# A change to a kernel

A Trainium2 kernel in raw Bass. Each change is traced through the code before it is run; then its result is given, and at the end why.

## The inputs

From the reference program:

~~~python
kernel_name = 'mk_cond_seq_d1_seqx_r4_96e6b1'
~~~

The reference program's inputs, by name, type and shape:

~~~text
x: float32 [8, 512, 256]
cond_1024: float32 [8, 256]
L0_cond_Wc: float32 [256, 1536]
L0_cond_bc: float32 [1536]
L0_cond_Wq: float32 [256, 256]
L0_cond_bq: float32 [256]
L0_cond_Wk: float32 [256, 256]
L0_cond_bk: float32 [256]
L0_cond_Wv: float32 [256, 256]
L0_cond_bv: float32 [256]
L0_cond_Wo: float32 [256, 256]
L0_cond_bo: float32 [256]
L0_cond_W1: float32 [256, 1024]
L0_cond_b1: float32 [1024]
L0_cond_W2: float32 [1024, 256]
L0_cond_b2: float32 [256]
~~~

## The kernel

This version passes the check below. Parts that the changes do not touch are left out, as marked.

~~~python
from contextlib import ExitStack
import concourse.bass as bass
from concourse import mybir
F32 = mybir.dt.float32
F32R = mybir.dt.float32r
BF16 = mybir.dt.bfloat16
ALU = mybir.AluOpType
ACT = mybir.ActivationFunctionType
AXX = mybir.AxisListType.X
NB, S, H = 8, 512, 256
NH, DH = 16, 16
MLP = 4 * H
P = 128
KC = H // P
TT = S // P
JT = MLP // P
NSLOT = 6
STACKED = 2 * NSLOT * 16
PART_SLOTS = (((0, 3, 5), (1, 4), (2,)), ((2, 4, 5), (1, 3), (0,)))
MROW = NSLOT * DH
KROWS = MROW + 2
G = 4
NG = NH // G
STEPS = NG * TT
EPS = 1e-5
ORDER = (0, 2, 1, 3)
PART_HOMES = {1: ("xn2", "xd", "yc"), 2: ("xa", "z", "xn2")}
QK_BANKS = (4, 5, 2, 3)
DOWN_BANK = 2
MOD_BANKS = (1, 6, 7)
C_STEADY = ((0,) * STEPS, (1, 1) + (3,) * (STEPS - 4) + (4, 3))
REST_STEADY = 0, (1, 1), 0, (0, 1, 0, 1), (0, 1, 0, 1), (1, 1, 1), (3, 3, 2, 2, 0, 0, 0, 0)
C_FIRST = {
# ... lines 34 to 36 left out
REST_FIRST = {
# ... lines 38 to 41 left out
ROW_ENDS = {0: (4, 8, 12, 16), 1: (8, 12, 16)}
BLOCKS = NH * TT
def row_ends(b):
    return ROW_ENDS.get(b, (NH,))
def row_groups(b):
    return len(row_ends(b))
def group_heads(b, g):
    return row_ends(b)[g - 1] if g else 0, row_ends(b)[g]
def rows_before(b, g):
    return sum(row_groups(n) for n in range(b)) + g
def group_blocks(b, g):
    return TT * row_ends(b)[g]
def max_column(b, h):
    first = next(group_heads(b, g)[0] for g in range(row_groups(b)) if h < group_heads(b, g)[1])
    return first + h
def c_blocks(i):
    return C_FIRST.get(i, C_STEADY)
def rest_blocks(i):
    return REST_FIRST.get(i, REST_STEADY)
TURN_BEHIND = {BLOCKS * b + group_blocks(b, g) + 1: (b, g) for b in ROW_ENDS for g in range(row_groups(b))}
SPLIT_BEHIND = {BLOCKS * b + group_blocks(b, g) - 1: (b, g) for b in range(NB) for g in range(row_groups(b))}
def score_banks():
    taken, order, bank_of, before = {}, 0, {}, {}
    def take(what, banks):
        nonlocal order
        bank = min(banks, key=lambda n: taken.get(n, (-1,))[0])
        bank_of[what], before[what] = bank, taken[bank][1] if bank in taken else None
        taken[bank] = order, what
        order += 1
    block = 0
    def blocks(count, banks, turn_banks=(6, 7)):
        nonlocal block
        for _ in range(count):
            take(block, banks)
            if block in TURN_BEHIND:
                take(TURN_BEHIND[block], turn_banks)
            block += 1
# ... lines 79 to 102 left out
WO_FIRST, WO_BANKS, WO_FIRST_BANKS = 2, (4, 5), (5, 7)
BANK_OF, BEFORE, AHEAD_OF_WO = score_banks()
def rows_behind():
    step_of, block = {}, 0
    for i in range(-1, NB - 1):
        if i >= 0:
            old, new = c_blocks(i)
            for s in range(STEPS):
                for _ in range(old[s] + new[s]):
                    step_of[block] = i, s
                    block += 1
        first, turn, mid, qk, v, up, down = rest_blocks(i)
        block += first + sum(map(sum, (turn, (mid,), qk, v, up, down)))
    return {step_of[q]: what for q, what in TURN_BEHIND.items() if q in step_of}
ROWS_BEHIND = rows_behind()
IDLE_START, IDLE_ATTENTION = (10, 2, 3, 6), (0, 0)
WO_AT, TURN_AT = 2, 6
LAST_TURN_AT, LAST_UP_AT = 4, 7
LAST_NORM_AT = 5
LAST_UP_BANKS, LAST_LEAD = (6, 7, 0, 1), 4
LAST_ROWS, LAST_TILE_BANK = (slice(0, 2), slice(2, 3), slice(3, 4)), 4
HB, HR = 2, 3
SH1, SC1, G1, SH2, SC2, G2 = range(6)
def dit_block(nc, x, c, Wc, bc, Wq, bq, Wk, bk, Wv, bv, Wo, bo, W1, b1, W2, b2, out,
              c6_scr, y_scr, r_scr):
    with ExitStack() as ctx:
        def sb(name, shape, dt=F32):
            return ctx.enter_context(nc.sbuf_tensor(name, shape, dt))
        def sem(name):
            return ctx.enter_context(nc.semaphore(name))
        ps = ctx.enter_context(nc.psum_tensor("ps", [P, 8, 512], F32))
        wqkvo = [sb(f"wqkvo_{n}", [P, 4, KC, H], F32R) for n in ("hi", "lo")]
# ... lines 135 to 142 left out
        ident = sb("ident", [P, P])
        few = sb("few", [P, 5 * TT + 2])
        mhalf, warm = few[:, 0:TT], few[:, 5 * TT:]
        mod = sb("mod", [P, 12, NB])
# ... lines 147 to 155 left out
        zh = [sb(f"zh{n}", [P, KC, S], F32R) for n in (1, 2)]
        zl = [sb(f"zl{n}", [P, KC, S], F32R) for n in (1, 2)]
        qst = [sb(f"qst{n}", [P, NH, S], BF16) for n in (0, 1)]
        kst = [sb(f"kst{n}", [P, NH, S], BF16) for n in (0, 1)]
        stage = qst[1][:].rearrange("p h s -> p (h s)").bitcast(F32).rearrange("p (n f) -> p n f", n=2)
# ... lines 161 to 177 left out
        def part_of(b, n, part):
            if b not in PART_HOMES:
                return parts[:, ORDER[n], part, :]
            home, slot = divmod(3 * n + part, 4)
            home = {"xa": xa, "xn2": xn[1], "xd": xd, "yc": yc, "z": z1}[PART_HOMES[b][home]]
            return home[:].rearrange("p n f -> p (n f)").bitcast(BF16)[:, slot * S:(slot + 1) * S]
# ... lines 184 to 196 left out
        hl = sb("hl", [P, HR, S], F32R)
        osb = xn[1]
        c_loaded, bc_loaded, bias_loaded = sem("c_loaded"), sem("bc_loaded"), sem("bias_loaded")
        wc_loaded = [sem("wc_loaded_first"), sem("wc_loaded_rest")]
        wqkvo_loaded, wmlp_loaded = [sem(f"wqkvo_loaded_{n}") for n in ("qk", "vo")], [sem(f"wmlp_loaded_{n}") for n in (1, 2)]
        row_biases_loaded, low_split, ones_set = sem("row_biases_loaded"), sem("low_split"), sem("ones_set")
        w_split, vo_split, mlp_split = sem("w_split"), sem("vo_split"), sem("mlp_split")
        c6_written, warm_set = sem("c6_written"), sem("warm_set")
        const_set, ident_set, krows_set = sem("const_set"), sem("ident_set"), sem("krows_set")
        krows_copied = sem("krows_copied")
        c_turned, c_exp, silu_done = sem("c_turned"), sem("c_exp"), sem("silu_done")
        c6_done, c6_added, mod_turned, mod_set = sem("c6_done"), sem("c6_added"), sem("mod_turned"), sem("mod_set")
        bias_turned, bias_set = sem("bias_turned"), sem("bias_set")
        xa_loaded, xb_loaded = sem("xa_loaded"), sem("xb_loaded")
        xd_loaded = sem("xd_loaded")
        ga_loaded = sem("ga_loaded")
        gm_loaded = sem("gm_loaded")
        stat_done = [sem(f"stat_done{n}") for n in (1, 2)]
        rstd_done = [sem(f"rstd_done{n}") for n in (1, 2)]
        xn_done = [sem(f"xn_done{n}") for n in (1, 2)]
        tp_done = [sem(f"tp_done{n}") for n in (1, 2)]
        z_done = [sem(f"z_done{n}") for n in (1, 2)]
        zh_done = [sem(f"zh_done{n}") for n in (1, 2)]
# ... lines 220 to 266 left out
        def schedule(step, engine):
            for i in range(-2, NB + 1):
                step(i, i % 2)
        def runs(i, lag):
            return not isinstance(i, int) or 0 <= i + lag < NB
        def later(i, lag, n):
            return not isinstance(i, int) or i + lag >= n
        def final(b):
            return isinstance(b, int) and b == NB - 1
        def z_of(n, b):
            return rb if n == 1 and final(b) else z[n]
        def zh_of(n, b):
            return zh[0] if final(b) else zh[n]
        def zl_of(n, b):
            return zl[0] if final(b) else zl[n]
        def xn_of(n, b):
            if n == 0 and at(b, 1):
                return x1
            return xd if n == 1 and final(b) else xn[n]
        def x1_of(b):
            return xa if final(b) else x1
        def at(b, n):
            return isinstance(b, int) and b == n
        def relieved(n, b):
            return n == 0 and (at(b, 0) or at(b, 1) or at(b, 2)) or n == 1 and final(b)
        def spared(b):
            return at(b, 1) or at(b, 2)
        def up_banks(b):
            return LAST_UP_BANKS if isinstance(b, int) and b >= NB - 2 else (4, 5)
        def early(i):
            return isinstance(i, int) and i < 0
        block = ctx.enter_context(nc.Block())
        @block.sync
        def _(sp):
# ... lines 301 to 306 left out
            def qkvo_weights(n, w, loaded):
                sp.dma_start(stage[:, 0, n * 512:(n + 1) * 512].rearrange("p (c f) -> p c f", c=KC),
                             w.rearrange("(c p) f -> p c f", p=P)).then_inc(loaded, 16)
# ... lines 310 to 326 left out
            def modulation_rows():
                sp.wait_ge(c6_added, 2)
                sp.dma_start(c6_scr[:], stage[0:NB, 1, 256:256 + 6 * H]).then_inc(c6_written, 16)
            def step(i, par):
                def load_maxima(b, g):
                    first, last = group_heads(b, g)
                    sp.wait_ge(mrow_done, rows_before(b, g) + 1)
                    for n in range(2):
                        sp.dma_start(qst[b % 2][MROW + n:MROW + n + 1, first:last, :], mrow[n * (last - first):(n + 1) * (last - first), :])\
                            .then_inc(m_loaded, 16)
# ... lines 337 to 375 left out
                elif runs(i, 0):
# ... lines 377 to 383 left out
                    for n in range(2):
                        sp.wait_ge(y_written[n], 32 * i + 32)
                    sp.dma_start(den, y_scr[:, DH, :].rearrange("h (a s) -> h a s", s=NH * S // P)).then_inc(den_loaded, 16)
                    sp.wait_ge(xg_done, i + 1)
                    for k in range(KC):
                        sp.dma_start(yc[:, k, :], y_scr[8 * k:8 * k + 8, 0:DH, :]).then_inc(yc_loaded, 16)
                def fill_stack(b, n, which=(0, 1, 2)):
                    j = ORDER[n]
                    w, m = divmod(j, KC)
                    stack = (qst, kst)[w][par]
                    for part in which:
                        sp.wait_ge((part_h, part_m, part_l)[part], 4 * b + n + 1)
                        for slot in PART_SLOTS[w][part]:
                            sp.dma_start(stack[slot:MROW:NSLOT, 8 * m:8 * m + 8, :], part_of(b, n, part)).then_inc(stack_loaded[m], 16)
                if early(i) and later(i, 2, 1):
                    sp.wait_ge(c6_written, 16)
                    sp.wait_ge(mod_turned, 2)
                    sp.wait_ge(bias_turned, 1)
                    sp.wait_ge(w_split, 2)
                    sp.wait_ge(vo_split, 2)
                if i == -1:
                    fill_stack(1, 0)
                    fill_stack(1, 2)
                    load_maxima(0, 0)
                    sp.wait_ge(low_split, 4)
                    sp.wait_ge(krows_set, 1)
                    sp.dma_start(kst[1][MROW:KROWS, :, :], kst[0][MROW:KROWS, :, :]).then_inc(krows_copied, 16)
                    fill_stack(1, 1)
                    load_maxima(0, 1)
                    fill_stack(1, 3)
                elif runs(i, 2):
                    if i == 0:
                        load_maxima(1, 0)
                    fill_stack(i + 2, 0, (0,) if i == 0 else (0, 1, 2))
                    if i != 0:
                        fill_stack(i + 2, 1)
                if runs(i, 0) and not final(i):
                    sp.wait_ge(rec_done, i + 1)
                    sp.dma_start(r_scr.rearrange("h (a s) -> (h a) s", s=NH * S // P), rec).then_inc(r_written, 16)
                if runs(i, 2) and i > 0:
                    fill_stack(i + 2, 2, (0,))
                elif i == 0:
                    fill_stack(i + 2, 0, (1, 2))
                if runs(i, 0) and not final(i):
                    sp.wait_ge(r_written, 16 * i + 16)
                    for k in range(KC):
                        sp.dma_start(rb[:, k, :], r_scr[8 * k:8 * k + 8].unsqueeze(1).broadcast_to([8, DH, S])).then_inc(rb_loaded, 16)
                if runs(i, 2) and i > 0:
                    fill_stack(i + 2, 2, (1, 2))
# ... lines 433 to 452 left out
            sp.wait_ge(out_written, 16 * NB + 32)
        @block.gpsimd
        def _(pool):
            pool.memset(ident[:], 0.0).then_inc(ident_set, 1)
            pool.wait_ge(ident_set, 1)
            pool.affine_select(out=ident[:], in_=ident[:], compare_op=ALU.not_equal, fill=1.0, base=0,
                               pattern=[[-1, P]], channel_multiplier=1).then_inc(ident_set, 1)
            pool.memset(warm[:], 0.0).then_inc(warm_set, 1)
            pool.memset(mhalf[:], -0.5).then_inc(const_set, 1)
            pool.wait_ge(const_set, 1)
            def mlp_weights(n):
                pool.wait_ge(mlp_split, n + 1)
                for f in (slice(0, 1024), slice(1024, 2048)):
                    pool.tensor_tensor(w_mlp_low[n][:, f], mlp_stage[:, 2048 * n:][:, f], w_mlp_high[n][:, f].bitcast(F32), ALU.subtract)\
                        .then_inc(low_split, 1)
            def value_weights():
                w = slice(2, 4)
                pool.wait_ge(vo_split, 1)
                pool.tensor_tensor(wqkvo[1][:, w].rearrange("p n c f -> p (n c f)"), stage[:, 0, 1024:2048],
                                   wqkvo[0][:, w].rearrange("p n c f -> p (n c f)").bitcast(F32), ALU.subtract).then_inc(vo_split, 1)
            def norm(n, b):
                pool.wait_ge(stat_done[n], 3 * b + 3)
                pool.tensor_tensor(rstd[n][:], vare[n][:], mhalf[:], ALU.pow).then_inc(rstd_done[n], 1)
            def z_lo(n, b):
                pool.wait_ge(zh_done[n], 2 * b + 2)
                pool.wait_ge(z_done[n], 2 * b + 2)
                pool.tensor_tensor(zl[n][:], z[n][:], zh[n][:].bitcast(F32), ALU.subtract).then_inc(zl_done[n], 1)
            def step(i, par):
                if runs(i, -1) and not final(i - 1):
                    norm(1, i - 1)
                if runs(i, 2) and later(i, 2, 2):
                    norm(0, i + 2)
                if early(i) and not later(i, 2, 1):
                    norm(0, 0)
                    value_weights()
                    norm(0, 1)
                def add_b2():
                    pool.wait_ge(gm_loaded, 16 * i)
                    pool.wait_ge(row_biases_loaded, 32)
                    pool.wait_ge(yh_done, i)
                    pool.wait_ge(yl_done, i)
                    pool.tensor_tensor(gbias, gm[:], b2_b[:], ALU.mult).then_inc(gb2_done, 1)
                    pool.wait_ge(gb2_done, i)
                    pool.wait_ge(xn_done[1], i)
                    pool.tensor_tensor(x1_of(i - 1)[:], x1_of(i - 1)[:], gbias.unsqueeze(1).broadcast_to([P, TT, H]),
                                       ALU.add).then_inc(x1g_done, 1)
                if runs(i, -1) and not final(i - 1):
                    add_b2()
                if runs(i, 0):
                    pool.wait_ge(ga_loaded, 16 * i + 16)
                    pool.wait_ge(row_biases_loaded, 32)
                    if later(i, 0, 1):
                        pool.wait_ge(x1g_done, i)
                    pool.tensor_tensor(gbias, ga[:], bo_b[:], ALU.mult).then_inc(gbo_done, 1)
                    pool.wait_ge(gbo_done, i + 1)
                    pool.wait_ge(xd_loaded, 16 * i + 16)
                    if runs(i, 2):
                        pool.wait_ge(xn_done[0], i + 3)
                    pool.tensor_tensor(xd[:], xd[:], gbias.unsqueeze(1).broadcast_to([P, TT, H]), ALU.add).then_inc(xg_done, 1)
                if early(i) and later(i, 2, 1):
                    pool.wait_ge(xn_done[0], 2)
                    mlp_weights(0)
                    pool.wait_ge(c6_done, 2)
# ... lines 516 to 530 left out
                if runs(i, -1):
                    b = i - 1
                    for j in range(JT):
                        if final(i) and j == LAST_NORM_AT:
                            pool.wait_ge(x1_gated, i + 1)
                            pool.wait_ge(xg_done, i + 1)
                            pool.tensor_tensor(xa[:, 0:2, :], xa[:, 0:2, :], xd[:, 0:2, :], ALU.add).then_inc(x1_done, 1)
                        if final(i) and j == LAST_NORM_AT + 1:
                            norm(1, i)
# ... lines 540 to 545 left out
                if runs(i, 0) and not final(i):
                    pool.wait_ge(x1_gated, i + 1)
                    pool.tensor_tensor(x1[:], x1[:], xd[:], ALU.add).then_inc(x1_done, 1)
            schedule(step, pool)
        @block.scalar
        def _(act):
            act.wait_ge(warm_set, 1)
            act.wait_ge(c_turned, 1)
            act.activation(z[0][:, 0, 0:KC * NB], ps[:, 0, 0:KC * NB], ACT.Exp, scale=-1.0).then_inc(c_exp, 1)
            act.wait_ge(const_set, 1)
            act.activation(kst[0][MROW:KROWS, :, :], mhalf[MROW:KROWS, 0:1].unsqueeze(2).broadcast_to([KROWS - MROW, NH, S]), ACT.Copy,
                           scale=2.0).then_inc(krows_set, 1)
            def load_table(func):
                act.activation(warm[:, 1:2], warm[:, 0:1], func)
            def modulate(n, b, banks, shift, scale):
                act.wait_ge(tp_done[n], b + 1)
                if n == 1 and later(b, 3, 3) and (not isinstance(b, int) or b + 3 < NB):
                    act.wait_ge(zl_done[0], b + 4)
                if n == 0 and later(b, -4, 0):
                    act.wait_ge(hl_done, JT * (b - 3))
                if n == 1 and later(b, -1, 0):
                    act.wait_ge(hl_done, JT * b)
                if n == 0 and later(b, 0, 1):
                    act.wait_ge(zl_done[0], b)
                for out, done in (((zh_of(n, b), zh_done[n]),) if relieved(n, b) else ()) + ((z_of(n, b), z_done[n]),):
                    for k in range(1 if n == 1 and final(b) else KC):
                        act.activation(out[:, k, :], ps[:, banks + k, :], ACT.Identity, bias=mod[:, 2 * shift + k, bass.ds(b, 1)],
                                       scale=mod[:, 2 * scale + k, bass.ds(b, 1)]).then_inc(done, 1)
            def maxima_rows(b, g):
                heads, before = 2 * (group_heads(b, g)[1] - group_heads(b, g)[0]), rows_before(b, g)
                act.wait_ge(mt_done, before + 1)
                if before:
                    act.wait_ge(m_loaded, 32 * before)
                act.activation(mrow[0:heads, :], ps[0:heads, BANK_OF[b, g], :], ACT.Copy).then_inc(mrow_done, 1)
            def evacuate_y(b, g):
                act.wait_ge(pv_done, STEPS * b + TT * g + TT)
                if g >= 2:
                    act.wait_ge(y_written[g % 2], 32 * b + 16)
                elif later(b, 0, 1):
                    act.wait_ge(yn_done, b)
                act.activation(ysb[:, g % 2, :], ps[:, 4 + g % 2, :], ACT.Copy).then_inc(y_evac, 1)
            def step(i, par):
                if runs(i, 0):
# ... lines 589 to 592 left out
                    for s in range(STEPS):
                        if s and (i, s - 1) in ROWS_BEHIND:
                            maxima_rows(*ROWS_BEHIND[i, s - 1])
                        for p in range(2):
                            act.wait_ge(st_done, 32 * i + 2 * s + p + 1)
                            if s >= 2:
                                act.wait_ge(pv_done, STEPS * i + s - 1)
                            elif later(i, 0, 1):
                                act.wait_ge(pv_done, STEPS * i)
                            act.activation(prob[:, s % 2, 2 * p:2 * p + 2, :], ps[:, 2 * p:2 * p + 2, :], ACT.Exp,
                                           scale=1.0 / DH).then_inc(exp_done, 1)
                        if s >= 5 and s % TT == 1 and not final(i):
                            evacuate_y(i, s // TT - 1)
                if runs(i, 2):
                    if not later(i, 2, 1):
                        act.wait_ge(mod_set, 2)
                    modulate(0, i + 2, 2, SH1, SC1)
                if early(i) and not later(i, 2, 1):
                    act.wait_ge(wqkvo_loaded[1], 32)
                    act.activation(wqkvo[0][:, 2:4].rearrange("p n c f -> p (n c f)"), stage[:, 0, 1024:2048], ACT.Copy).then_inc(vo_split, 1)
                if runs(i, 0) and not final(i):
                    evacuate_y(i, NG - 1)
                if runs(i, -1) and not final(i - 1) and not final(i):
                    modulate(1, i - 1, 0, SH2, SC2)
                if runs(i, 2):
                    b = i + 2
                    if i == 0:
                        maxima_rows(1, 0)
                    for n, j in enumerate(ORDER):
# ... lines 622 to 626 left out
                        act.activation(part_of(b, n, 0), ps[:, QK_BANKS[n], :], ACT.Identity,
                                       bias=bqk[:, j // 2, j % 2:j % 2 + 1]).then_inc(part_h, 1)
                        if spared(b):
                            act.wait_ge(part_l, 4 * b + n - 1)
                            act.activation(rest[:, n % 2, :], ps[:, QK_BANKS[n], :], ACT.Identity,
                                           bias=bqk[:, j // 2, j % 2:j % 2 + 1]).then_inc(rest_done, 1)
                        if at(b, 0) and n % 2:
                            act.wait_ge(wmlp_loaded[n // 2], 16)
                            act.activation(w_mlp_high[n // 2], mlp_stage[:, 2048 * (n // 2):2048 * (n // 2 + 1)], ACT.Copy).then_inc(mlp_split, 1)
                    for n in range(2):
                        act.wait_ge(v_done, 2 * b + n + 1)
# ... lines 638 to 660 left out
        def _(pe):
            def three(out_, ah, al, bh, bl, start, stop=True):
                for n, (a, b) in enumerate(((ah, bh), (ah, bl), (al, bh))):
                    m = pe.matmul(out_, a, b, start=start and n == 0, stop=stop and n == 2, skip_group_check=True)
                return m
            def idle(products, bank):
                for _ in range(products):
                    pe.matmul(ps[:, bank, 0:P], ident[:], ident[:], start=True, stop=True)
# ... lines 669 to 672 left out
            m.then_inc(c_turned, 1)
            def modulation(chunks):
                pe.wait_ge(wc_loaded[min(chunks[0], 1)], 16 * KC)
                for n in chunks:
                    for k in range(KC):
                        m = pe.matmul(ps[0:NB, MOD_BANKS[n], :], yc[:, 1, k * NB:(k + 1) * NB],
                                      wc_half[k][:, n * 512:(n + 1) * 512], start=k == 0, stop=k == KC - 1)
                m.then_inc(c6_done, 1)
            def turn_modulation(turn, first, last):
                pe.wait_ge(c6_added, turn)
                for n in range(first, last):
                    m = pe.transpose(ps[:, 0, 64 + n * NB:64 + (n + 1) * NB], stage[0:NB, 1, 256 + n * P:256 + (n + 1) * P], ident[0:NB, 0:NB])
                m.then_inc(mod_turned, 1)
            idle(IDLE_START[0], 7)
            pe.wait_ge(silu_done, 3)
            modulation((0,))
            idle(IDLE_START[1], 7)
            turn_modulation(1, 0, 4)
            pe.wait_ge(bias_loaded, 64)
            nb = 3 * KC + JT
            pe.transpose(ps[:, 1, 0:nb], stage[0:nb, 1, 1792:1920], ident[0:nb, 0:nb]).then_inc(bias_turned, 1)
            idle(IDLE_START[2], 7)
            def transposes(n, b, bank):
                pe.wait_ge(xn_done[n], b + 1)
                for k in range(KC):
                    for t in range(TT):
                        m = pe.transpose(ps[:, bank + k, t * P:(t + 1) * P], xn_of(n, b)[:, t, k * P:(k + 1) * P], ident[:])
                m.then_inc(tp_done[n], 1)
            block_at = [0]
            def columns(out, weights, moving):
                for n in range(4):
                    m = pe.matmul(out[32 * n:32 * n + 32, :], weights[:, 32 * n:32 * n + 32], moving, start=True, stop=True,
                                  skip_group_check=True)
                return m
            def whole(out, weights, moving):
                return pe.matmul(out, weights, moving, start=True, stop=True)
            spare_used = {}
            def spare_free(bank):
                if bank in spare_used:
                    pe.wait_ge(max_done, spare_used.pop(bank))
            def taken_by(what):
                if isinstance(what, tuple):
                    pe.wait_ge(mrow_done, rows_before(*what) + 1)
                elif what is not None:
                    pe.wait_ge(max_done, what + 1)
            def scores(i, par, blocks, product=whole, copy=None):
                for _ in range(blocks if runs(i, 1) else 0):
# ... lines 720 to 725 left out
                    if BANK_OF[q] < 6:
                        spare_used[BANK_OF[q]] = q + 1
                    product(ps[:, BANK_OF[q], :], qst[1 - par][0:MROW, h, t * P:(t + 1) * P], kst[1 - par][0:MROW, h, :]).then_inc(s_done, 1)
                    if copy is not None:
                        whole(ps[:, copy, :], qst[1 - par][0:MROW, h, t * P:(t + 1) * P], kst[1 - par][0:MROW, h, :])
                    if q in TURN_BEHIND:
                        turn_maxima(*TURN_BEHIND[q])
            def turn_maxima(b, g):
                first, last = group_heads(b, g)
                pe.wait_ge(max_split, rows_before(b, g) + 1)
                taken_by(BEFORE[b, g])
                for t in range(TT):
                    m = pe.transpose(ps[0:2 * (last - first), BANK_OF[b, g], t * P:(t + 1) * P], mx[b % 2][:, t, 2 * first:2 * last], ident[:])
                m.then_inc(mt_done, 1)
            def pv(b, par, s):
                g, kt = s // TT, s % TT
                pe.wait_ge(exp_done, 32 * b + 2 * s + 2)
                if kt == 0:
                    if g >= 2:
                        pe.wait_ge(y_evac, NG * b + g - 1)
                    elif b == 1 and g == 0:
                        pe.wait_ge(vaug_done, 6)
                    elif later(b, 0, 1):
                        pe.wait_ge(x1_gated, b)
                    spare_free(4 + g % 2)
                for q in range(G):
                    m = pe.matmul(ps[32 * q:32 * q + 32, 4 + g % 2, :], vaug[par][:, kt, G * g + q, :], prob[:, s % 2, q, :],
                                  start=kt == 0, stop=kt == TT - 1, skip_group_check=True)
                m.then_inc(pv_done, 1)
            def transposed_scores(b, par, s, p, product=whole):
                g, kt = s // TT, s % TT
                for q in (2 * p, 2 * p + 1):
                    m = product(ps[:, q, :], kst[par][0:KROWS, G * g + q, kt * P:(kt + 1) * P], qst[par][0:KROWS, G * g + q, :])
                m.then_inc(st_done, 1)
            def first_transposed(b, par, p):
                if p == 0:
                    pe.wait_ge(m_loaded, 32 * rows_before(b, 1))
                    spare_free(0)
                    spare_free(1)
                    if at(b, 1):
                        pe.wait_ge(krows_copied, 16)
                    pe.wait_ge(part_l, 4 * (b + 2) if runs(b, 1) else 4 * NB)
                elif later(b, 0, 2):
                    pe.wait_ge(o_gated, b - 1)
                transposed_scores(b, par, 0, p)
            def step(i, par):
# ... lines 772 to 796 left out
                def up(j, which=range(3 * KC)):
# ... lines 798 to 803 left out
                    else:
                        if j == 0:
                            pe.wait_ge(zh_done[1], 2 * i)
                        if final(i):
                            pe.wait_ge(z_done[1], 2 * i)
                        if final(b):
                            pe.wait_ge(gelu_done, JT * b)
# ... lines 811 to 820 left out
                        low_norm, low_weights = n >= 2 * KC, n < 2 * KC and n % 2
                        m = pe.matmul(ps[:, banks[j % len(banks)], :], w1[low_weights][:, k, f], (zl_of if low_norm else zh_of)(1, b)[:, k, :],
                                      start=n == 0, stop=n == 3 * KC - 1)
                    if 3 * KC - 1 in which:
                        m.then_inc(w1_done, 1)
                if has_c:
                    if not later(i, 0, 1):
                        pe.wait_ge(ones_set, 2)
                        pe.wait_ge(krows_set, 1)
                        for p in range(2):
                            first_transposed(i, par, p)
                    pe.wait_ge(vaug_done, 2 * (i + 2) if has_b else 2 * NB)
                    for s in range(STEPS):
                        old, new = (n[s] for n in c_blocks(i))
                        def between(first, last):
                            scores(i - 1, 1 - par, min(last, old) - first, columns)
                            scores(i, par, min(last, old + new) - max(first, old), columns)
                        for g in range(1, row_groups(i)):
                            if s * G == group_heads(i, g)[0] * TT:
# ... lines 840 to 863 left out
                            up(1, (n,))
                    pe.wait_ge(exp_done, 32 * (i + 1))
                if early(i) and has_b:
                    pe.wait_ge(mod_turned, 2)
                    scores(i, par, first_blocks)
                if has_a:
                    if later(i, 2, 1) and not has_c:
                        pe.wait_ge(rest_done, 4 * (i + 2))
                    pe.wait_ge(part_m, 4 * (i + 2))
                    transposes(0, i + 2, 2)
                if has_c:
                    pv(i, par, STEPS - 1)
                if early(i) and has_b:
                    pe.wait_ge(mod_set, 3)
                scores(i, par, turn_blocks[0])
                if has_mlp and not final(i - 1) and not final(i):
                    transposes(1, i - 1, 0)
                scores(i, par, turn_blocks[1])
                if has_a:
                    b = i + 2
                    if not later(i, 2, 1):
                        idle(IDLE_START[3], 7)
                        pe.wait_ge(w_split, 2)
                    for m in range(2):
                        for w in range(2):
# ... lines 889 to 891 left out
                            for k in range(KC):
                                if m == 0 and w == 0:
                                    pe.wait_ge(zh_done[0], 2 * b + k + 1)
                                for n in range(2):
                                    pe.matmul(ps[:, QK_BANKS[2 * m + w], :], wqkvo[n][:, w, k, m * P:(m + 1) * P], zh[0][:, k, :],
# ... lines 897 to 982 left out
        def _(dve):
# ... lines 984 to 990 left out
            def statistics(n, b, src, t):
                if t == 0:
                    if later(b, 0, 1):
                        dve.wait_ge(xn_done[n], b)
                    if n == 1:
                        dve.wait_ge(x1_done, b + 2 if final(b) else b + 1)
                    elif at(b, 1):
                        dve.wait_ge(xb_loaded, 16)
                    else:
                        dve.wait_ge(xa_loaded, 16 if at(b, 0) else 16 * b)
                m = dve.bn_stats(stats[n][:, t, :], src[:, t, :])
                if t == TT - 1:
                    m.then_inc(stat_done[n], 1)
            def variance(n, b):
                dve.wait_ge(stat_done[n], 3 * b + 1)
                dve.memset(vare[n][:], EPS)
                for t in range(TT):
                    m = dve.bn_aggr(mv[n][:, t, :], stats[n][:, t, :])
                m.then_inc(stat_done[n], 1)
                dve.wait_ge(stat_done[n], 3 * b + 2)
                dve.tensor_tensor(vare[n][:], mv[n][:, :, 1], vare[n][:], ALU.add).then_inc(stat_done[n], 1)
            def normalise(n, b, src, t):
                if t == 0:
                    dve.wait_ge(rstd_done[n], b + 1)
                    if n == 1 and later(b, 0, 1) and not final(b):
                        dve.wait_ge(out_written, 16 * b)
                    dve.wait_ge(stat_done[n], 3 * b + 3)
                m = dve.tensor_scalar(xn_of(n, b)[:, t, :], src[:, t, :], mv[n][:, t, 0:1], rstd[n][:, t:t + 1],
                                      ALU.subtract, ALU.mult)
                if t == TT - 1:
                    m.then_inc(xn_done[n], 1)
            def norm_piece(n, b, src, k):
                if k < TT:
                    statistics(n, b, src, k)
                elif k == TT:
                    variance(n, b)
                elif k > TT:
                    normalise(n, b, src, k - TT - 1)
            def add_c6(turn, first, banks):
                c6 = stage[0:NB, 1, 256 + first:256 + first + 512 * len(banks)]
                dve.wait_ge(c6_done, turn)
                dve.wait_ge(bc_loaded, 16)
                dve.tensor_tensor(c6, ps[0:NB, banks[0]:banks[-1] + 1, :].rearrange("p n f -> p (n f)"), c6, ALU.add).then_inc(c6_added, 1)
            def set_modulation(turn, first, last, scale):
                dve.wait_ge(mod_turned, turn)
                dve.tensor_copy(mod[:, first:last, :].rearrange("p n b -> p (n b)"), ps[:, 0, 64 + first * NB:64 + last * NB]).then_inc(mod_set, 1)
                dve.wait_ge(mod_set, 2 * turn - 1)
                dve.tensor_scalar(mod[:, 2 * scale:2 * scale + 2, :], mod[:, 2 * scale:2 * scale + 2, :], 1.0, None, ALU.add).then_inc(mod_set, 1)
            def query_weights():
                w = slice(0, 2)
                src = stage[:, 0, 0:1024]
                dve.wait_ge(wqkvo_loaded[0], 32)
                dve.tensor_copy(wqkvo[0][:, w].rearrange("p n c f -> p (n c f)"), src).then_inc(w_split, 1)
                dve.wait_ge(w_split, 1)
                dve.tensor_tensor(wqkvo[1][:, w].rearrange("p n c f -> p (n c f)"), src,
                                  wqkvo[0][:, w].rearrange("p n c f -> p (n c f)").bitcast(F32), ALU.subtract).then_inc(w_split, 1)
            for t in range(TT):
                statistics(0, 0, xa, t)
            variance(0, 0)
            add_c6(1, 0, (1,))
            for t in range(TT):
                normalise(0, 0, xa, t)
            set_modulation(1, 0, 4, SC1)
            query_weights()
            dve.wait_ge(bias_turned, 1)
            dve.tensor_copy(bias_t[:], ps[:, 1, 0:3 * KC + JT]).then_inc(bias_set, 1)
            dve.wait_ge(bias_set, 1)
            block_at = [0]
            def row_max(i, blocks):
                for _ in range(blocks if runs(i, 1) else 0):
                    q = block_at[0]
                    block_at[0] = q + 1
                    dve.wait_ge(s_done, q + 1)
                    h, t = q % BLOCKS // TT, q % TT
                    at_column = max_column(i + 1, h)
                    dve.tensor_reduce(mx[(i + 1) % 2][:, t, at_column:at_column + 1], ps[:, BANK_OF[q], :], AXX, ALU.max).then_inc(max_done, 1)
                    if q in SPLIT_BEHIND:
                        split_maxima(*SPLIT_BEHIND[q])
            def z_hi(n, b):
                if relieved(n, b):
                    return
                for k in range(KC):
                    dve.wait_ge(z_done[n], 2 * b + k + 1)
                    dve.tensor_copy(zh_of(n, b)[:, k, :], z_of(n, b)[:, k, :]).then_inc(zh_done[n], 1)
            def z_lo(n, b):
                dve.wait_ge(zh_done[n], 2 * (b + 1))
                dve.wait_ge(z_done[n], 2 * (b + 1))
                dve.tensor_tensor(zl_of(n, b)[:], z_of(n, b)[:], zh_of(n, b)[:].bitcast(F32), ALU.subtract).then_inc(zl_done[n], 1)
            def last_evacuate(g):
                dve.wait_ge(pv_done, STEPS * (NB - 1) + TT * g + TT)
                dve.tensor_copy(last_ysb[:, g, :], ps[:, 4 + g % 2, :]).then_inc(y_evac, 1)
            def last_modulate(b):
                dve.wait_ge(tp_done[1], b + 1)
                dve.wait_ge(zl_done[0], NB)
                dve.wait_ge(hl_done, JT * b)
                for out, done in ((zh[1], zh_done[1]), (z[1], z_done[1])):
                    for k in range(KC):
                        dve.tensor_scalar(out[:, k, :], ps[:, up_banks(b)[k], :], mod[:, 2 * SC2 + k, b:b + 1], mod[:, 2 * SH2 + k, b:b + 1],
                                          ALU.mult, ALU.add).then_inc(done, 1)
            def last_reciprocal(k):
                dve.wait_ge(last_den_loaded[k], 32)
                dve.reciprocal(last_rec[:, k, :], last_den[:, k, :]).then_inc(rec_done, 1)
            def last_norm(k):
                dve.wait_ge(last_loaded[k], 32)
                dve.tensor_tensor(last_yc[:, k, :], last_yc[:, k, :], last_rb[:, k, :], ALU.mult).then_inc(last_normed, 1)
                dve.wait_ge(last_normed, k + 1)
                dve.tensor_scalar(yh[:, k, :], last_yc[:, k, :], bv_t[:, k:k + 1], None, ALU.add).then_inc(yh_done, 1)
                dve.wait_ge(yh_done, NB + k)
                dve.scalar_tensor_tensor(out=yl[:, k, :], in0=last_yc[:, k, :], scalar=bv_t[:, k:k + 1], in1=yh[:, k, :].bitcast(F32),
                                         op0=ALU.add, op1=ALU.subtract).then_inc(yl_done, 1)
            def split_maxima(b, g):
                first, last = group_heads(b, g)
                high, low = mx[b % 2][:, :, 2 * first:first + last], mx[b % 2][:, :, first + last:2 * last]
                dve.wait_ge(max_done, BLOCKS * b + group_blocks(b, g))
                dve.tensor_copy(mx_round[:, :, first:last], high).then_inc(max_rounded, 1)
                dve.wait_ge(max_rounded, rows_before(b, g) + 1)
                dve.tensor_tensor(low, high, mx_round[:, :, first:last], ALU.subtract).then_inc(max_split, 1)
# ... lines 1108 to 1219 left out
                def last_residual(n):
                    ts = slice(2 * n, 2 * n + 2)
                    dve.wait_ge(wo_done, 2 * i + n + 1)
                    dve.wait_ge(xg_done, i + 1)
                    dve.tensor_tensor(xa[:, ts, :], ps[:, 4 + n, :].rearrange("p (t f) -> p t f", t=2),
                                      ga[:].unsqueeze(1).broadcast_to([P, 2, H]), ALU.mult).then_inc(x1_gated, 1)
                    if n == 1:
                        dve.wait_ge(x1_gated, i + n + 1)
                        dve.tensor_tensor(xa[:, ts, :], xa[:, ts, :], xd[:, ts, :], ALU.add).then_inc(last_added, 1)
                def last_statistics():
                    dve.wait_ge(last_added, 1)
                    for t in (2, 3):
                        dve.bn_stats(stats[1][:, t, :], xa[:, t, :])
                    dve.wait_ge(x1_done, NB)
                    dve.bn_stats(stats[1][:, 0, :], xa[:, 0, :])
                    dve.bn_stats(stats[1][:, 1, :], xa[:, 1, :]).then_inc(stat_done[1], 1)
                def last_modulate_second():
                    dve.wait_ge(tp_done[1], NB)
                    for out, done in ((zh_of(1, i), zh_done[1]), (z_of(1, i), z_done[1])):
                        dve.tensor_scalar(out[:, 1, :], ps[:, 5, :], mod[:, 2 * SC2 + 1, i:i + 1], mod[:, 2 * SH2 + 1, i:i + 1],
                                          ALU.mult, ALU.add).then_inc(done, 1)
                def output_sum(b, ts):
                    dve.wait_ge(x1g_done, b + 1)
                    dve.tensor_tensor(osb[:, ts, :], osb[:, ts, :], x1_of(b)[:, ts, :], ALU.add).then_inc(o_done, 1)
# ... lines 1244 to 1299 left out
_INS = ["x", "cond_1024"] + ["L0_cond_" + n for n in ("Wc", "bc", "Wq", "bq", "Wk", "bk", "Wv", "bv", "Wo", "bo", "W1", "b1", "W2", "b2")]
QK_FEATURES = tuple("L0_cond_" + n for n in ("Wq", "bq", "Wk", "bk"))
def kernel(**inputs):
# ... lines 1303 to 1308 left out
    for name in _INS:
# ... lines 1310 to 1314 left out
        args.append(nc.dram_tensor(f"in_{name}_dram", a.shape, _mybir.dt.from_np(a.dtype), kind="ExternalInput").ap())
    args.append(nc.dram_tensor("out_0_dram", (NB, S, H), _mybir.dt.float32, kind="ExternalOutput").ap())
    args.append(nc.dram_tensor("c6_scratch", (NB, 6 * H), _mybir.dt.float32).ap())
    args.append(nc.dram_tensor("y_scratch", (NH, 2 * DH, S), _mybir.dt.float32).ap())
    args.append(nc.dram_tensor("r_scratch", (NH, S), _mybir.dt.float32).ap())
# ... lines 1320 to 1323 left out
~~~

## The check

Each version is built for the chip and then run in the instruction-level simulator with its race detector on. The run must end, and the outputs must be finite and agree with the reference within bounds. A version can fail by a data race, a semaphore race, a deadlock, NaN or inf, wrong values, a read of memory that it has not written, or a refusal by the build. The simulator fills memory that was never written with NaN and refuses most reads of bytes that still belong to an earlier tile.

## Change 1, to the kernel above

~~~diff
--- before.py
+++ after.py
@@ -115,7 +115,7 @@
         block += first + sum(map(sum, (turn, (mid,), qk, v, up, down)))
     return {step_of[q]: what for q, what in TURN_BEHIND.items() if q in step_of}
 ROWS_BEHIND = rows_behind()
-IDLE_START, IDLE_ATTENTION = (10, 2, 3, 6), (0, 0)
+IDLE_START, IDLE_ATTENTION = (10, 2, 2, 3), (0, 0)
 WO_AT, TURN_AT = 2, 6
 LAST_TURN_AT, LAST_UP_AT = 4, 7
 LAST_NORM_AT = 5
@@ -203,7 +203,7 @@
         w_split, vo_split, mlp_split = sem("w_split"), sem("vo_split"), sem("mlp_split")
         c6_written, warm_set = sem("c6_written"), sem("warm_set")
         const_set, ident_set, krows_set = sem("const_set"), sem("ident_set"), sem("krows_set")
-        krows_copied = sem("krows_copied")
+        krows_half_set, krows_copied = sem("krows_half_set"), sem("krows_copied")
         c_turned, c_exp, silu_done = sem("c_turned"), sem("c_exp"), sem("silu_done")
         c6_done, c6_added, mod_turned, mod_set = sem("c6_done"), sem("c6_added"), sem("mod_turned"), sem("mod_set")
         bias_turned, bias_set = sem("bias_turned"), sem("bias_set")
@@ -407,6 +407,7 @@
                     load_maxima(0, 0)
                     sp.wait_ge(low_split, 4)
                     sp.wait_ge(krows_set, 1)
+                    sp.wait_ge(krows_half_set, 1)
                     sp.dma_start(kst[1][MROW:KROWS, :, :], kst[0][MROW:KROWS, :, :]).then_inc(krows_copied, 16)
                     fill_stack(1, 1)
                     load_maxima(0, 1)
@@ -460,6 +461,14 @@
             pool.memset(warm[:], 0.0).then_inc(warm_set, 1)
             pool.memset(mhalf[:], -0.5).then_inc(const_set, 1)
             pool.wait_ge(const_set, 1)
+            pool.memset(kst[0][MROW:KROWS, 0:NH // 2, :], -1.0).then_inc(krows_half_set, 1)
+            pool.wait_ge(krows_half_set, 1)
+            def query_weights():
+                w = slice(0, 2)
+                pool.wait_ge(xn_done[0], 1)
+                pool.wait_ge(w_split, 1)
+                pool.tensor_tensor(wqkvo[1][:, w].rearrange("p n c f -> p (n c f)"), stage[:, 0, 0:1024],
+                                   wqkvo[0][:, w].rearrange("p n c f -> p (n c f)").bitcast(F32), ALU.subtract).then_inc(w_split, 1)
             def mlp_weights(n):
                 pool.wait_ge(mlp_split, n + 1)
                 for f in (slice(0, 1024), slice(1024, 2048)):
@@ -484,6 +493,7 @@
                     norm(0, i + 2)
                 if early(i) and not later(i, 2, 1):
                     norm(0, 0)
+                    query_weights()
                     value_weights()
                     norm(0, 1)
                 def add_b2():
@@ -553,8 +563,18 @@
             act.wait_ge(c_turned, 1)
             act.activation(z[0][:, 0, 0:KC * NB], ps[:, 0, 0:KC * NB], ACT.Exp, scale=-1.0).then_inc(c_exp, 1)
             act.wait_ge(const_set, 1)
-            act.activation(kst[0][MROW:KROWS, :, :], mhalf[MROW:KROWS, 0:1].unsqueeze(2).broadcast_to([KROWS - MROW, NH, S]), ACT.Copy,
-                           scale=2.0).then_inc(krows_set, 1)
+            act.activation(kst[0][MROW:KROWS, NH // 2:NH, :], mhalf[MROW:KROWS, 0:1].unsqueeze(2).broadcast_to([KROWS - MROW, NH // 2, S]),
+                           ACT.Copy, scale=2.0).then_inc(krows_set, 1)
+            act.wait_ge(wqkvo_loaded[0], 32)
+            act.activation(wqkvo[0][:, 0:2].rearrange("p n c f -> p (n c f)"), stage[:, 0, 0:1024], ACT.Copy).then_inc(w_split, 1)
+            def first_modulate():
+                act.wait_ge(tp_done[0], 1)
+                act.wait_ge(mod_set, 2)
+                for k in range(KC):
+                    if k:
+                        act.wait_ge(z_done[0], 1)
+                    act.activation(zh[0][:, k, :], ps[:, 2 + k, :], ACT.Identity, bias=mod[:, 2 * SH1 + k, 0:1],
+                                   scale=mod[:, 2 * SC1 + k, 0:1]).then_inc(zh_done[0], 1)
             def load_table(func):
                 act.activation(warm[:, 1:2], warm[:, 0:1], func)
             def modulate(n, b, banks, shift, scale):
@@ -605,8 +625,9 @@
                             evacuate_y(i, s // TT - 1)
                 if runs(i, 2):
                     if not later(i, 2, 1):
-                        act.wait_ge(mod_set, 2)
-                    modulate(0, i + 2, 2, SH1, SC1)
+                        first_modulate()
+                    else:
+                        modulate(0, i + 2, 2, SH1, SC1)
                 if early(i) and not later(i, 2, 1):
                     act.wait_ge(wqkvo_loaded[1], 32)
                     act.activation(wqkvo[0][:, 2:4].rearrange("p n c f -> p (n c f)"), stage[:, 0, 1024:2048], ACT.Copy).then_inc(vo_split, 1)
@@ -683,21 +704,22 @@
                 for n in range(first, last):
                     m = pe.transpose(ps[:, 0, 64 + n * NB:64 + (n + 1) * NB], stage[0:NB, 1, 256 + n * P:256 + (n + 1) * P], ident[0:NB, 0:NB])
                 m.then_inc(mod_turned, 1)
-            idle(IDLE_START[0], 7)
-            pe.wait_ge(silu_done, 3)
-            modulation((0,))
-            idle(IDLE_START[1], 7)
-            turn_modulation(1, 0, 4)
-            pe.wait_ge(bias_loaded, 64)
-            nb = 3 * KC + JT
-            pe.transpose(ps[:, 1, 0:nb], stage[0:nb, 1, 1792:1920], ident[0:nb, 0:nb]).then_inc(bias_turned, 1)
-            idle(IDLE_START[2], 7)
             def transposes(n, b, bank):
                 pe.wait_ge(xn_done[n], b + 1)
                 for k in range(KC):
                     for t in range(TT):
                         m = pe.transpose(ps[:, bank + k, t * P:(t + 1) * P], xn_of(n, b)[:, t, k * P:(k + 1) * P], ident[:])
                 m.then_inc(tp_done[n], 1)
+            idle(IDLE_START[0], 7)
+            pe.wait_ge(silu_done, 3)
+            modulation((0,))
+            idle(IDLE_START[1], 7)
+            transposes(0, 0, 2)
+            turn_modulation(1, 0, 4)
+            pe.wait_ge(bias_loaded, 64)
+            nb = 3 * KC + JT
+            pe.transpose(ps[:, 1, 0:nb], stage[0:nb, 1, 1792:1920], ident[0:nb, 0:nb]).then_inc(bias_turned, 1)
+            idle(IDLE_START[2], 7)
             block_at = [0]
             def columns(out, weights, moving):
                 for n in range(4):
@@ -827,6 +849,7 @@
                     if not later(i, 0, 1):
                         pe.wait_ge(ones_set, 2)
                         pe.wait_ge(krows_set, 1)
+                        pe.wait_ge(krows_half_set, 1)
                         for p in range(2):
                             first_transposed(i, par, p)
                     pe.wait_ge(vaug_done, 2 * (i + 2) if has_b else 2 * NB)
@@ -870,7 +893,8 @@
                     if later(i, 2, 1) and not has_c:
                         pe.wait_ge(rest_done, 4 * (i + 2))
                     pe.wait_ge(part_m, 4 * (i + 2))
-                    transposes(0, i + 2, 2)
+                    if later(i, 2, 1):
+                        transposes(0, i + 2, 2)
                 if has_c:
                     pv(i, par, STEPS - 1)
                 if early(i) and has_b:
@@ -1036,22 +1060,22 @@
                 dve.tensor_copy(mod[:, first:last, :].rearrange("p n b -> p (n b)"), ps[:, 0, 64 + first * NB:64 + last * NB]).then_inc(mod_set, 1)
                 dve.wait_ge(mod_set, 2 * turn - 1)
                 dve.tensor_scalar(mod[:, 2 * scale:2 * scale + 2, :], mod[:, 2 * scale:2 * scale + 2, :], 1.0, None, ALU.add).then_inc(mod_set, 1)
-            def query_weights():
-                w = slice(0, 2)
-                src = stage[:, 0, 0:1024]
-                dve.wait_ge(wqkvo_loaded[0], 32)
-                dve.tensor_copy(wqkvo[0][:, w].rearrange("p n c f -> p (n c f)"), src).then_inc(w_split, 1)
-                dve.wait_ge(w_split, 1)
-                dve.tensor_tensor(wqkvo[1][:, w].rearrange("p n c f -> p (n c f)"), src,
-                                  wqkvo[0][:, w].rearrange("p n c f -> p (n c f)").bitcast(F32), ALU.subtract).then_inc(w_split, 1)
+            def first_modulate():
+                dve.wait_ge(tp_done[0], 1)
+                dve.wait_ge(mod_set, 2)
+                for k in (1, 0):
+                    if k == 0:
+                        dve.wait_ge(zh_done[0], 1)
+                    dve.tensor_scalar(z[0][:, k, :], ps[:, 2 + k, :], mod[:, 2 * SC1 + k, 0:1], mod[:, 2 * SH1 + k, 0:1],
+                                      ALU.mult, ALU.add).then_inc(z_done[0], 1)
             for t in range(TT):
                 statistics(0, 0, xa, t)
             variance(0, 0)
-            add_c6(1, 0, (1,))
             for t in range(TT):
                 normalise(0, 0, xa, t)
+            add_c6(1, 0, (1,))
             set_modulation(1, 0, 4, SC1)
-            query_weights()
+            first_modulate()
             dve.wait_ge(bias_turned, 1)
             dve.tensor_copy(bias_t[:], ps[:, 1, 0:3 * KC + JT]).then_inc(bias_set, 1)
             dve.wait_ge(bias_set, 1)
~~~

### Trace

1. Hunks, in order.
 - `IDLE_START` goes from (10, 2, 3, 6) to (10, 2, 2, 3): counts of dummy products in bank 7.
 - New semaphore `krows_half_set`.
 - SP waits for it before copying `kst[0][MROW:KROWS]` to `kst[1]`.
 - Pool gains a memset of `kst[0]` rows 96 to 97, heads 0 to 7, and a `query_weights` that writes `wqkvo[1][:, 0:2]` and raises `w_split`.
 - Pool calls it between `norm(0, 0)` and `value_weights()`.
 - Scalar fills only heads 8 to 15, copies `stage[:, 0, 0:1024]` into `wqkvo[0][:, 0:2]` (`w_split`), and gains `first_modulate`.
 - Scalar's block-0 `modulate` becomes `first_modulate`.
 - PE defines `transposes` earlier and runs `transposes(0, 0, 2)` in the prologue, banks 2 and 3.
 - PE waits for `krows_half_set` before the first transposed scores.
 - PE skips the block-0 transposes in the step.
 - Vector loses `query_weights`, gains its own `first_modulate`, and runs `add_c6(1, 0, (1,))` after the normalise.

2. Idle counts. `idle` writes `ps[:, bank, 0:P]` in bank 7, and no wait counts these products. Only timing changes.

3. The -1 rows. MROW = 6*16 = 96 and KROWS = 98. Pool writes heads 0..7 with -1.0; Scalar writes `NH // 2:NH` with -0.5*2.0 = -1.0. The halves are disjoint and together cover 16 heads. The operand is SBUF, which Pool may write. Readers are the SP copy, now behind both semaphores, and `transposed_scores`, whose first use waits for `krows_set` and `krows_half_set`. `scores` stops at row MROW. Does the memset, now ahead of `c_turned`, hit bytes of another early buffer? Aliases in lines 161 to 177 are left out. The old Scalar fill already wrote all these bytes as soon as `c_turned` and `const_set` allowed, so only something consumed by `c_turned` could be exposed. That transpose feeds bank 0 columns 0 to 15, KC*NB columns from the 8-row condition. Nothing printed places it in rows 96 to 97.

4. `w_split`. Scalar's copy gives 1; Pool runs `pool.wait_ge(w_split, 1)` and its subtract gives 2. The two increments are ordered by that wait, so value 2 implies both. PE waits for 2 before the QK products, and SP waits for 2 before `fill_stack(1, 0)` overwrites `qst[1]`, which is `stage`. Scalar's read of stage is ordered through Pool. The first reader of `wqkvo[0]`, Pool, sees Scalar's bytes, and Scalar first waits `wqkvo_loaded[0]` at 32. Operand types match `value_weights`, with F32 inputs through a bitcast, all in SBUF.

5. Does Scalar's early wait for `wqkvo_loaded[0]` close a cycle? Before the change Vector waited for it in its prologue, ahead of bias and any second `add_c6`. The load therefore cannot depend on anything after that, `c6_added` 2 included. What could lie before it (`c_turned`, `mod_set` 2, `xn_done[0]`) is produced now by Vector, Pool and PE without Scalar passing this wait; Scalar's `c_exp` and `krows_set` come earlier in its queue. No cycle.

6. Prologue chain. Pool `norm(0, 0)` waits `stat_done[0]` 3, from Vector `variance`. It gives `rstd_done` 1, Vector normalises, and `xn_done[0]` is 1. PE does `modulation((0,))` (`c6_done` 1), then `transposes(0, 0, 2)` on `xn_done[0]` 1, then waits `c6_added` 1. Vector reaches `add_c6` after normalising, with `c6_done` 1 available. PE turns the modulation, `mod_turned` 1, and Vector sets `mod_set` 2. Pool's `query_weights` waits `xn_done[0]` 1 and `w_split` 1, both upstream. `value_weights` waits for Scalar's `vo_split`, after `first_modulate`. The chain ends.

7. Banks in the prologue. The transposes take 2 and 3. `add_c6` reads bank 1, overwritten by the bias transpose only after `c6_added` 1. Turned modulation is in bank 0, idle products in 7. No pair meets in one bank.

8. `first_modulate` on two engines. Scalar starts with k = 0 from bank 2 and gives `zh_done[0]` 1. Vector starts with k = 1 from bank 3 and gives `z_done[0]` 1. Scalar's k = 1 waits `z_done[0]` 1; Vector's k = 0 waits `zh_done[0]` 1. Each first trip needs only `tp_done[0]` 1 and `mod_set` 2, so there is no mutual stall. Could both read one bank at once? The Trainium skill, on PSUM, states that even read against read of one bank and quadrant raises a collision. The crossed waits keep the engines apart: bank 3 passes to Scalar after Vector is done, and bank 2 the other way.

9. Values. SH1 = 0 and SC1 = 1 pick `mod` columns 0, 1 and 2, 3, set by `set_modulation(1, 0, 4, SC1)`. Vector computes mult then add, Scalar scale and bias. Rounding of z can differ slightly from what zh was rounded from, but `zl = z - zh` is formed from z itself, so zh + zl still represents z. Only one tensor input comes from PSUM, with two fp32 pointer scalars, which is legal.

10. `z_done[0]` now comes from Vector for block 0 and Scalar for block 1. Can a wait for 2 be met by Scalar? `modulate(0, 1)` waits `zl_done[0]` 1, and `z_lo` waited for `z_done` 2 first. Ordered. `z_hi` returns for block 0 because `relieved(0, 0)` holds. PE's `zh_done[0]` waits 1 and 2 match k = 0, 1 on Scalar.

11. z_done order is reversed for block 0: 1 means k = 1. Does a PE wait rely on the old order before writing bank 2 in the m = 1 QK products? Bank 2 needs Vector's k = 0 read finished, `z_done[0]` 2. Lines 889 to 891 and 897 onward are left out. A guard through `zl_done[0]`, or through `z_done` 2, covers it; a guard at count 1 would not. The printed lines do not show one of that kind, so this remains the open risk.

12. z[0] also holds the early `c_exp` values. Vector's write follows `mod_set` 2, itself behind `c6_done`, behind PE's `silu_done` 3, as Scalar's write was before. That chain closes it.

13. Removed lines: the old block-0 `modulate` had only `tp_done` and `mod_set` 2 as active waits (`later(0, -4, 0)` is false), and both return in the two `first_modulate`s. Vector's lost `wqkvo_loaded[0]` wait moved to the sole reader that needs it. `tp_done[0]` still counts one per block, since the step skips block 0.

14. Forecast: no printed line fails. The riskiest access is the pair of readers of banks 2 and 3, closed by `act.wait_ge(z_done[0], 1)` and `dve.wait_ge(zh_done[0], 1)`. The residue is the unseen guard on bank 2 before the m = 1 QK products. A pass is expected.

Verdict before the run: it passes the check (chance of passing: 84 in 100).

### Result

The version passed the check. It also gave the right result on a Trainium2 chip.

## Why change 1 passed

A near version failed with a data race:

~~~text
RaceCondition: Serialization hazard (Pool instruction with Q7 core 6 writing SBUF partitions 96-111 then Pool instruction with Q7 core 0 writing SBUF partitions 96-111): the earlier instruction is Pool instruction #9 and engine Pool is only synchronized with Pool instructions through #5 when the current instruction issues; two Q7 cores both reading, or both writing, the same 16 SBUF partitions at the same time can corrupt data and hang the Pool engine (seen on trn2 hardware). Make the Pool engine wait for the earlier instruction's completion before it issues the current one.
Earlier instruction:
[cut]
~~~

From that version to this one:

~~~diff
--- before.py
+++ after.py
@@ -461,6 +461,7 @@
             pool.memset(warm[:], 0.0).then_inc(warm_set, 1)
             pool.memset(mhalf[:], -0.5).then_inc(const_set, 1)
+            pool.wait_ge(const_set, 1)
             pool.memset(kst[0][MROW:KROWS, 0:NH // 2, :], -1.0).then_inc(krows_half_set, 1)
-            pool.wait_ge(const_set, 1)
+            pool.wait_ge(krows_half_set, 1)
             def query_weights():
                 w = slice(0, 2)
~~~

The easiest place to break is on Pool itself. `pool.memset(kst[0][MROW:KROWS, 0:NH // 2, :], -1.0)` starts at partition 96, so, with the cores counted from the operand's start partition as in the message, its core 0 writes there. The full-height `mhalf` and `warm` memsets start at 0, so their core 6 owns 96 to 111. Different cores thus follow each other on the same 16 partitions. The Trainium skill, on the GPSIMD engine, says successive Pool instructions do not hold the cores to each other.

In the passing version `pool.wait_ge(const_set, 1)` stands before the rows memset, so the `mhalf` memset has finished first. `pool.wait_ge(krows_half_set, 1)` after it holds back later Pool work, such as the power in `norm(0, 0)`.

The near version put the `const_set` wait behind the rows memset and had no `krows_half_set` wait there. Its message has core 6 writing 96-111 in instruction #9, then core 0 writing the same, with Pool synchronized only through #5: the second is the rows memset, the only printed Pool instruction that starts at 96, and the first is a full-height write ahead of it, by its place most likely the `mhalf` memset. That message states the deciding rule. The run shows the need for the first wait; dropping only the second was not run.

The split banks 2 and 3 rest on the crossed `z_done[0]` and `zh_done[0]` waits.

The trace in hindsight. The forecast was right, but the trace missed the risk that the near version met. Step 3 closed the new memset with "The operand is SBUF, which Pool may write" and never set it beside the neighbouring Pool instructions; neither Pool wait was weighed. Step 14 accordingly named the bank 2 and 3 readers as riskiest.

Step 13 holds in "the sole reader that needs it": `stage[:, 0, 0:1024]` has two readers, but only Scalar's copy needs the load wait, since Pool's subtract is ordered through `w_split` 1.

Steps 8 to 10 soundly close the split modulation. Step 11 rested on left-out lines; the pass shows no race reported on bank 2 there, without showing which guard does it. Step 3's early alias doubt and step 12's silu chain also rested on unprinted lines.

To carry over. When a Pool instruction starting at another partition is added, check for a completion wait or an explicit drain on Pool between it and each other Pool instruction that reads the same 16 partitions where it reads, or writes them where it writes, through a different core, even if the buffers differ.
